# A change to a kernel

A Trainium2 kernel in raw Bass. Each change is traced through the code before it is run; then its result is given, and at the end why.

## The inputs

From the reference program:

~~~python
kernel_name = 'mk_xattn_ffn_d4_seqx_r8_612d60'
~~~

The reference program's inputs, by name, type and shape:

~~~text
x: float32 [8, 128, 128]
ctx_1024: float32 [8, 128, 128]
L0_xattn_wq_w: float32 [128, 128]
L0_xattn_wq_b: float32 [128]
L0_xattn_wk_w: float32 [128, 128]
L0_xattn_wk_b: float32 [128]
L0_xattn_wv_w: float32 [128, 128]
L0_xattn_wv_b: float32 [128]
L0_xattn_wo_w: float32 [128, 128]
L0_xattn_wo_b: float32 [128]
L0_ffn_Wg: float32 [128, 8]
L0_ffn_gamma: float32 [8, 128]
L0_ffn_beta: float32 [8, 128]
L0_ffn_W1: float32 [8, 128, 512]
L0_ffn_b1: float32 [8, 512]
L0_ffn_W2: float32 [8, 512, 128]
L0_ffn_b2: float32 [8, 128]
L1_xattn_Wk: float32 [128, 128]
L1_xattn_bk: float32 [128]
L1_xattn_Wv: float32 [128, 128]
L1_xattn_bv: float32 [128]
L1_xattn_Wq: float32 [16, 128, 128]
L1_xattn_bq: float32 [16, 128]
L1_xattn_Wo: float32 [2048, 128]
L1_xattn_bo: float32 [128]
L1_xattn_Wg: float32 [128, 512]
L1_xattn_bg: float32 [512]
L1_xattn_Wl: float32 [128, 512]
L1_xattn_bl: float32 [512]
L1_xattn_Wm: float32 [512, 128]
L1_xattn_bm: float32 [128]
L1_xattn_g1: float32 [128]
L1_xattn_b1: float32 [128]
L1_xattn_g2: float32 [128]
L1_xattn_b2: float32 [128]
L1_ffn_Wg: float32 [128, 16]
L1_ffn_bg: float32 [16]
L1_ffn_bias: float32 [16]
L1_ffn_W1: float32 [16, 128, 256]
L1_ffn_b1: float32 [16, 256]
L1_ffn_W2: float32 [16, 256, 128]
L1_ffn_b2: float32 [16, 128]
L2_xattn_Wq: float32 [128, 128]
L2_xattn_bq: float32 [128]
L2_xattn_Wk: float32 [128, 128]
L2_xattn_bk: float32 [128]
L2_xattn_Wv: float32 [128, 128]
L2_xattn_bv: float32 [128]
L2_xattn_Wo: float32 [128, 128]
L2_xattn_bo: float32 [128]
L2_ffn_router_w: float32 [8, 128]
L2_ffn_w_gate: float32 [8, 128, 512]
L2_ffn_w_up: float32 [8, 128, 512]
L2_ffn_w_down: float32 [8, 512, 128]
L3_xattn_w_sim: float32 [384]
L3_xattn_b_sim: float32 [1]
L3_xattn_W_qv: float32 [512, 128]
L3_xattn_b_qv: float32 [128]
L3_ffn_router_w: float32 [8, 128]
L3_ffn_router_b: float32 [8]
L3_ffn_w1: float32 [8, 128, 512]
L3_ffn_b1: float32 [8, 512]
L3_ffn_w2: float32 [8, 512, 128]
L3_ffn_b2: float32 [8, 128]
L3_ffn_gamma: float32 [128]
L3_ffn_beta: float32 [128]
~~~

## The kernel

This version passes the check below. Parts that the changes do not touch are left out, as marked.

~~~python
import concourse.bass as bass
from concourse import mybir
from contextlib import ExitStack
NB, P, D = 8, 128, 128
T = NB * P
H = 16
DH = D // H
E0, F0 = 8, 512
E1, F1 = 16, 256
E2, F2 = 8, 512
F3 = 512
FM = 512
# ... lines 13 to 17 left out
    at = 0
# ... lines 19 to 37 left out
def pipelined(eng, order, groups, iterations, close):
    for stage, n, back in stages(order, groups, True, False):
        stage(0, n)
    close()
    if iterations > 1:
        with eng.Fori(1, iterations) as it:
            for stage, n, back in stages(order, groups, True, True):
                stage(it - back, n)
            close()
    for stage, n, back in stages(order, groups, False, True):
        stage(iterations - 1, n)
    close()
class Steps:
    def __init__(self, eng, sem):
        self.eng, self.sem, self.n = eng, sem, 0
    def one(self):
        self.n += 1
        return 1
    def close(self):
        if self.n:
            self.eng.wait_ge(self.sem, self.n)
            self.eng.sem_inc(self.sem, -self.n)
            self.n = 0
def build(nc, x_in, ctx_in, ctxT_in, cols_in, rows_in, sq_in, w0_in, w1q_in, w1o_in, w1m_in, w1_in,
# ... lines 62 to 69 left out
    with ctx:
        def sb(name, shape, dt=F32):
            return ctx.enter_context(nc.sbuf_tensor(name, shape, dt))
        def sem(name):
            return ctx.enter_context(nc.semaphore(name))
        x = sb("x_tok", [P, NB, D])
        xn = sb("xn_tok", [P, NB, D])
        xnT = sb("xn_feat", [D, T])
        ctxT = sb("ctx_feat", [D, T])
        kT = sb("keys_feat", [D, T])
        qT = sb("queries_feat", [D, T])
        iv = sb("values_ctx", [P, NB, D])
        mv = sb("values_state", [P, NB, D])
        xm = iv
        ctx_tok = mv
        att = sb("att_tok", [P, NB, D])
# ... lines 86 to 105 left out
        qmk = part(2, t=P)
# ... lines 107 to 121 left out
        in_hi = sb("input_hi", [D, 2, T], F32R)
# ... lines 123 to 126 left out
        wq1 = sb("wq1", [D, H, D])
        wo1 = sb("wo1", [D, H, D])
        headsT_hi, headsT_lo, headsT_hi32 = h_hi[:, 4:6, :], h_lo[:, 4:6, :], h_hi32[:, 4:6, :]
        wq_hi = (in_hi[:, 1, :], w_hi[:, 1, :])
        wq_lo = (in_lo[:, 1, :], w_lo[:, 1, :])
        wo_hi = (w2_hi[:, :, :].rearrange("p a t -> p (a t)"), h_hi[:, 6:8, :].rearrange("p a t -> p (a t)"))
        wo_lo = (w2_lo[:, :, :].rearrange("p a t -> p (a t)"), h_lo[:, 6:8, :].rearrange("p a t -> p (a t)"))
# ... lines 134 to 140 left out
        ones = sb("ones", [P, 1])
        neg_half = sb("neg_half", [P, NB])
        expert_no = sb("expert_number", [P, E1])
        stats = sb("stats", [P, NB, 6])
        mean_var = sb("mean_var", [P, NB, 2])
        var_eps = sb("var_eps", [P, NB])
        rstd = sb("rstd", [P, NB])
# ... lines 148 to 180 left out
        def col(name, i=0, n=1):
            at = COLS[name][0] + i
            return cols[:, bass.ds(at, n)] if not isinstance(at, int) else cols[:, at:at + n]
        def row(name):
            at, n = ROWS[name]
            return rows[:, at:at + n]
        def row_b(name):
            return row(name)[:, None, :].broadcast_to([P, NB, D])
        def w(name, i=0, n=None):
            at, size = SQS[name]
            return sq[:, at + i:at + i + (n or size)]
        banks = [ctx.enter_context(nc.psum_tensor(f"banks{i}", [P, 2, 512], F32)) for i in range(4)]
        bank = [banks[i // 2][:, i % 2, :] for i in range(8)]
        def b4(i):
            return bank[i][:, :].rearrange("p (a b) -> p a b", a=4)
# ... lines 196 to 214 left out
        var_ready = sem("var_ready")
        rstd_ready = sem("rstd_ready")
        norm_tok_ready = sem("norm_tok_ready")
        transposed = sem("transposed")
        feat_ready = sem("feat_ready")
        feat_ready_dve = sem("feat_ready_dve")
        projected = sem("projected")
        qkv_ready = sem("qkv_ready")
# ... lines 223 to 225 left out
        scores_done = sem("scores_done")
        neg_max_ready = sem("neg_max_ready")
        probs_ready = sem("probs_ready")
        probsT_done = sem("probsT_done")
        probsT_done_b = sem("probsT_done_b")
        inverse_wide_ready = sem("inverse_wide_ready")
        probsT_ready = sem("probsT_ready")
# ... lines 233 to 244 left out
        v_free = sem("v_free")
        v_ready = sem("v_ready")
# ... lines 247 to 261 stand in the diff
        wo_done = sem("wo_done")
        wo_free = sem("wo_free")
# ... lines 264 to 274 left out
        input_hi_ready = sem("input_hi_ready")
        w_in_ready = [sem("w_in_ready0"), sem("w_in_ready1")]
        w_in_free = [sem("w_in_free0"), sem("w_in_free1")]
        w_out_free = [sem("w_out_free0"), sem("w_out_free1")]
        y_done = sem("y_done")
# ... lines 280 to 288 stand in the diff
        y_copied = sem("y_copied")
        y_turned = sem("y_turned")
        y_read = sem("y_read")
# ... lines 292 to 428 left out
        def halves(eng, order, f, close, between={}, before_last=None, after_first=None):
# ... lines 430 to 534 left out
        def _(pool):
# ... lines 536 to 566 left out
            def inverse_roots(halves=(0, 1)):
                for half in halves:
                    four = slice(4 * half, 4 * half + 4)
                    pool.wait_ge(var_ready, 1)
                    pool.sem_inc(var_ready, -1)
                    pool.tensor_tensor(rstd[:, four], var_eps[:, four], neg_half[:, four], ALU.pow)\
                        .then_inc(rstd_ready, 1)
# ... lines 574 to 654 left out
            def mixed(f):
# ... lines 656 to 677 left out
                def scale(s, fc):
                    e, half, h = s // 2, s % 2, h_full[:, f.slot(s, fc), :]
                    pool.wait_ge(cw_wide_loaded[e % 2], f.wide_count(e))
                    pool.wait_ge(first_ready, f.first_count(s, fc))
                    pool.tensor_tensor(h, h, cw_wide[:, e % 2, half * 512:(half + 1) * 512], ALU.mult)\
                        .then_inc(scaled_ready, 1)
# ... lines 684 to 701 left out
            def mlp_rows():
                pool.wait_ge(rows_wanted, 1)
                pool.sem_inc(rows_wanted, -1)
                pool.tensor_tensor(mv[:, :, :], xm[:, :, :], row_b("bm1"), ALU.add).then_inc(rows_added, 1)
                pool.tensor_tensor(x[:, :, :], x[:, :, :], row_b("be2"), ALU.add).then_inc(rows_added, 1)
# ... lines 707 to 711 left out
            def low_heads(raw, hi, lo, k, count):
                pool.wait_ge(attn_rounded, count)
                pool.tensor_tensor(lo[k], head_group(raw, k), hi[k].bitcast(F32), ALU.subtract)\
                    .then_inc(attn_split, 1)
# ... lines 716 to 740 stand in the diff
                def mlp_weights(it, n):
                    part = slice(512 * (n // 2 % 2), 512 * (n // 2 % 2) + 512)
# ... lines 743 to 750 left out
                    else:
                        pool.wait_ge(st.sem, st.n)
                        pool.tensor_tensor(w_lo[:, 0, part], w_in[:, part], w_hi[:, 0, part], ALU.subtract)\
                            .then_inc(st.sem, st.one())
                    if n == 18:
# ... lines 756 to 767 stand in the diff
            inverse_roots()
            narrow_attention(False)
            split_weights(ffn0, 0)
# ... lines 771 to 779 stand in the diff
            inverse_roots((0, 0, 1, 1))
            split_weights(ffn1, 0)
            mixed(ffn1)
            inverse_roots()
# ... lines 784 to 792 left out
        def _(act):
            st = Steps(act, act_steps)
            def evacuate_transposed(dst, also=(), split=False, at=0):
                for half in range(2):
                    act.wait_ge(transposed, 1)
                    act.sem_inc(transposed, -1)
                    tokens = slice(half * 512, (half + 1) * 512)
                    act.activation(dst[:, tokens], bank[at + half][:, :], ACT.Copy).then_inc(st.sem, st.one())
                    if split:
# ... lines 802 to 804 left out
                        act.sem_inc(input_hi_ready, 1)
                act.wait_ge(st.sem, st.n)
                act.sem_inc(feat_ready, 1)
# ... lines 808 to 810 left out
            def enter_halves(f):
                def take(half):
                    act.wait_ge(transposed, 1)
                    act.sem_inc(transposed, -1)
                    tokens = slice(half * 512, (half + 1) * 512)
                    source = bank[f.entry_bank(half)][:, :]
                    act.activation(in_hi[:, 0, tokens], source, ACT.Copy).then_inc(st.sem, st.one())
                    act.activation(xnT[:, tokens], source, ACT.Copy).then_inc(st.sem, st.one())
                    act.wait_ge(st.sem, st.n)
                    act.sem_inc(input_hi_ready, 1)
                    act.sem_inc(feat_ready, 1)
                take(0)
                return take
            def narrow_attention(prune):
                def exps(it, n):
                    act.wait_ge(neg_max_ready, 1)
                    act.sem_inc(neg_max_ready, -1)
                    for i in range(8):
                        h = 8 * (n % 2) + i
                        act.activation(prob[:, n // 2 % 2, h, :], b8(n % 3)[:, i, :], ACT.Exp,
                                       bias=neg_max8[:, n % 4, i:i + 1],
# ... lines 832 to 835 left out
                    if not prune:
                        act.sem_inc(probs_ready, 1)
                def copy_first(it, n):
                    act.wait_ge(probsT_done, 1)
                    act.sem_inc(probsT_done, -1)
# ... lines 841 to 846 left out
                if prune:
                    pipelined(act, [(exps, range(UNITS), 1), (copy_first, range(UNITS), 3)], UNITS, 1, st.close)
                else:
                    pipelined(act, [(exps, range(UNITS), 1)], UNITS, 1, st.close)
            def round_heads():
                act.wait_ge(w1_attn_loaded, 32)
# ... lines 853 to 903 stand in the diff
                act.activation(gap_exp[:, :], gap[:, :], ACT.Exp).then_inc(gap_exp_ready, 1)
# ... lines 905 to 920 left out
            def mixed(f):
# ... lines 922 to 930 left out
                def high_part(s, fc):
                    j = f.slot(s, fc)
                    act.wait_ge(weighted_ready, f.weighted_count(s, fc))
                    if f.gated:
                        act.activation(h_hi[:, j, :], bank[f.up_bank(s, fc)][:, :], ACT.Copy).then_inc(hi_ready, 1)
# ... lines 936 to 993 left out
                for half in range(2):
                    act.wait_ge(outputs_done, f.outputs_count(f.steps - 2 + half))
                    act.activation(y_feat[:, 4 * half:4 * half + 4, :], b4(f.sums[half]), ACT.Copy)\
                        .then_inc(sums_ready, 1)
            act.wait_ge(cols_loaded, 16)
            evacuate_transposed(xnT)
            narrow_attention(False)
            evacuate_transposed(xnT)
# ... lines 1002 to 1016 stand in the diff
            evacuate_transposed(xnT)
            narrow_attention(True)
            mixed(ffn2)
            evacuate_transposed(xnT, also=[feat_ready_dve])
            for g in range(2):
                act.wait_ge(x3_neg, 1)
                act.sem_inc(x3_neg, -1)
                for i in range(4):
                    b = 4 * g + i
                    act.activation(prob[:, 0, b, :], b4(g)[:, i, :], ACT.Exp,
                                   bias=neg_max[:, g, i:i + 1], accum_out=z[:, 0, b:b + 1])\
# ... lines 1028 to 1038 left out
        def _(pe):
            def mm(o, l, rh, start=True, stop=True, **kw):
                return pe.matmul(o, l, rh, start=start, stop=stop, **kw)
            def transpose_half(half, src, at):
                pe.wait_ge(norm_tok_ready, 1)
                pe.sem_inc(norm_tok_ready, -1)
                for i in range(4):
                    t = pe.transpose(b4(at)[:, i, :], src[:, 4 * half + i, :], ident[:, :])
                t.then_inc(transposed, 1)
            def transpose_tiles(src):
                for half in range(2):
                    transpose_half(half, src, half)
            def project(weight, src, at, halves=(0, 1), done=projected):
# ... lines 1052 to 1059 stand in the diff
            def split_products(o, left, right, start, stop):
                mm(o, left(LOW), right(HIGH), start=start, stop=False)
                mm(o, left(HIGH), right(LOW), start=False, stop=False)
                return mm(o, left(HIGH), right(HIGH), start=False, stop=stop)
            def narrow_attention(prune):
                def scores(it, n):
# ... lines 1066 to 1077 left out
                    m.then_inc(scores_done, 1)
                def turn(it, n):
                    pe.wait_ge(probs_ready, 1)
                    pe.sem_inc(probs_ready, -1)
# ... lines 1082 to 1095 left out
                def values(it, n):
                    pe.wait_ge(probsT_ready, 2)
                    pe.sem_inc(probsT_ready, -2)
# ... lines 1099 to 1108 left out
                def turn_sums(it, n):
# ... lines 1110 to 1152 left out
            def wide_attention():
                def queries(it, n):
                    h, tokens = n % 16, slice(n // 16 * 512, n // 16 * 512 + 512)
# ... lines 1156 to 1249 stand in the diff
                m.then_inc(router_done, 1)
            def turn_weights(experts):
# ... lines 1252 to 1269 left out
            def ffn(f, b2=None, source=None, router=None):
                def hidden(i, n):
# ... lines 1272 to 1285 left out
                    tokens = slice(half * 512, (half + 1) * 512)
                    for fc in range(f.FC):
# ... lines 1288 to 1291 left out
                        elif f.gated and (begun or fc == 3):
                            pe.wait_ge(h_ready, f.FC + (fc == 3) if begun else 1)
                        at_bank = f.hidden_bank(n, fc)
                        m = split_products(bank[at_bank][:, :],
                                           lambda part: f.w1((w_lo, w_hi)[part], sub, fc),
# ... lines 1297 to 1304 stand in the diff
                                               True, True)
                        m.then_inc(h_done, 1)
                def output(i, n):
# ... lines 1308 to 1315 left out
                    for t in range(4):
                        tokens = slice(t * P, (t + 1) * P)
# ... lines 1318 to 1324 left out
                def routing():
                    if source is not None:
                        pe.wait_ge(feat_ready, 2)
                        pe.sem_inc(feat_ready, -2)
# ... lines 1329 to 1336 left out
            def mixed(f, b2, source, router):
                def hidden(s):
# ... lines 1339 to 1349 left out
                    tokens = slice(half * 512, (half + 1) * 512)
# ... lines 1351 to 1412 left out
                def output(s):
# ... lines 1414 to 1466 left out
            pe.wait_ge(feat_ready, 1)
            pe.sem_inc(feat_ready, -1)
            project(w("wq0"), xnT, 6)
            pe.wait_ge(qkv_ready, 1)
            pe.sem_inc(qkv_ready, -1)
# ... lines 1472 to 1474 left out
            pe.wait_ge(feat_ready, 1)
            pe.sem_inc(feat_ready, -1)
            transpose_tiles(att)
            pe.wait_ge(feat_ready, 1)
            pe.sem_inc(feat_ready, -1)
            ffn(ffn0, b2_0, None, w("r0"))
            pe.wait_ge(sq_rest_loaded, 16)
# ... lines 1482 to 1492 stand in the diff
            wide_attention()
            ffn(mlp1, None, iv)
            mixed(ffn1, b2_1, xn, w("r1"))
            project(w("wk2"), ctxT, 2)
            project_tok(w("wv2"), ctxT, 4)
            transpose_tiles(xn)
            pe.wait_ge(feat_ready, 1)
            pe.sem_inc(feat_ready, -1)
            project(w("wq2"), xnT, 6)
            pe.wait_ge(qkv_ready, 1)
            pe.sem_inc(qkv_ready, -1)
# ... lines 1504 to 1507 left out
            pe.wait_ge(feat_ready, 1)
            pe.sem_inc(feat_ready, -1)
# ... lines 1510 to 1557 left out
        def _(dve):
            st = Steps(dve, dve_steps)
            def norm_stats(half, src, eps):
                batches = range(4 * half, 4 * half + 4)
                four = slice(4 * half, 4 * half + 4)
                dve.wait_ge(st.sem, st.n)
                for b in batches:
                    dve.bn_stats(stats[:, b, :], src[:, b, :]).then_inc(st.sem, st.one())
                dve.wait_ge(st.sem, st.n)
                for b in batches:
                    dve.bn_aggr(mean_var[:, b, :], stats[:, b, :]).then_inc(st.sem, st.one())
                dve.wait_ge(st.sem, st.n)
                dve.tensor_scalar(var_eps[:, four], mean_var[:, four, 1], eps, None, ALU.add)\
                    .then_inc(st.sem, st.one())
                dve.wait_ge(st.sem, st.n)
                dve.sem_inc(var_ready, 1)
            def norm_apply(half, src, dst, give=None, gamma=None, shift=None, meanwhile=None):
                batches = range(4 * half, 4 * half + 4)
                if gamma:
                    for b in batches:
                        dve.scalar_tensor_tensor(src[:, b, :], src[:, b, :], mean_var[:, b, 0:1],
                                                 row(gamma), ALU.subtract, ALU.mult)\
                            .then_inc(st.sem, st.one())
                    dve.wait_ge(st.sem, st.n)
                if meanwhile:
                    meanwhile()
                dve.wait_ge(rstd_ready, 1)
                dve.sem_inc(rstd_ready, -1)
                for b in batches:
                    if gamma:
                        dve.scalar_tensor_tensor(dst[:, b, :], src[:, b, :], rstd[:, b:b + 1], shift(b),
                                                 ALU.mult, ALU.add).then_inc(st.sem, st.one())
                    else:
                        dve.tensor_scalar(dst[:, b, :], src[:, b, :], mean_var[:, b, 0:1], rstd[:, b:b + 1],
                                          ALU.subtract, ALU.mult).then_inc(st.sem, st.one())
                dve.wait_ge(st.sem, st.n)
                if give:
                    dve.sem_inc(give, 1)
# ... lines 1596 to 1622 left out
            def copy_values(dst, at, bias):
                for half in range(2):
                    dve.wait_ge(projected, 1)
                    dve.sem_inc(projected, -1)
                    dve.tensor_tensor(dst[:, 4 * half:4 * half + 4, :], b4(at + half),
                                      row(bias)[:, None, :].broadcast_to([P, 4, D]), ALU.add)\
                        .then_inc(st.sem, st.one())
            def narrow_attention(prune):
# ... lines 1631 to 1707 left out
                def keep_values(it, n):
# ... lines 1709 to 1712 left out
                    dve.tensor_tensor(v_kept[:, :, :, :].rearrange("p b h c -> p (b h) c"),
                                      v_wide[:, :, :, :].rearrange("p b h c -> p (b h) c"),
                                      bank[7][:, 0:2 * H][:, :, None].broadcast_to([P, 2 * H, 32]),
                                      ALU.mult).then_inc(st.sem, st.one())
# ... lines 1717 to 1732 left out
            def attention_output():
                dve.wait_ge(x_bias_ready, 1)
                dve.sem_inc(x_bias_ready, -1)
                for half in range(2):
# ... lines 1737 to 1739 left out
                    dve.tensor_tensor(part, part, b4(2 + half), ALU.add).then_inc(st.sem, st.one())
                    norm_stats(half, x, 1e-5)
            def mlp_norm(half, *args):
# ... lines 1743 to 1770 stand in the diff
                    dve.wait_ge(st.sem, st.n)
                    dve.tensor_tensor(m, m, own, ALU.max).then_inc(st.sem, st.one())
                    dve.wait_ge(st.sem, st.n)
# ... lines 1774 to 1786 stand in the diff
                        .then_inc(st.sem, st.one())
                    dve.wait_ge(st.sem, st.n)
# ... lines 1789 to 1828 stand in the diff
                lg = logits[:, :, 0:experts]
# ... lines 1830 to 1852 left out
                dve.tensor_scalar(w_a[:, :], gap_exp[:, :], 1.0, None, ALU.add).then_inc(st.sem, st.one())
# ... lines 1854 to 1856 left out
                dve.tensor_tensor(w_b[:, :], w_a[:, :], gap_exp[:, :], ALU.mult).then_inc(st.sem, st.one())
# ... lines 1858 to 1891 left out
            def split_input(half):
                tokens = slice(half * 512, (half + 1) * 512)
                dve.wait_ge(input_hi_ready, 1)
                dve.sem_inc(input_hi_ready, -1)
                dve.tensor_tensor(in_lo[:, 0, tokens], xnT[:, tokens], in_hi[:, 0, tokens],
                                  ALU.subtract).then_inc(input_ready, 1)
            def scaled_input(e, sub):
                for half in range(2):
                    tokens = slice(half * 512, (half + 1) * 512)
# ... lines 1901 to 1906 left out
            def ffn(f, finish, between={}, before_last=None):
# ... lines 1908 to 1922 left out
                def output(i, n):
# ... lines 1924 to 2009 left out
            def residual_into(dst):
                def finish(e, n, ps):
                    part = dst[:, 4 * n:4 * n + 4, :]
                    dve.tensor_tensor(part, part, ps, ALU.add).then_inc(st.sem, st.one())
# ... lines 2014 to 2027 left out
            dve.sem_inc(qkv_ready, 1)
# ... lines 2029 to 2039 left out
            def weights0():
                route(E0, [], give=[cw_ready])
                dve.tensor_tensor(cw_sum[:, :], w_a[:, :], w_b[:, :], ALU.add).then_inc(st.sem, st.one())
                dve.wait_ge(st.sem, st.n)
                for b in range(NB):
                    dve.scalar_tensor_tensor(x[:, b, :], xn[:, b, :], cw_sum[:, b:b + 1], x[:, b, :],
                                             ALU.mult, ALU.add).then_inc(st.sem, st.one())
                dve.wait_ge(st.sem, st.n)
            def last_half():
                add_biases()
                norm_stats(0, x, 1e-5)
            ffn(ffn0, combine, {0: weights0, 2: lambda: copy_weights(E0)}, last_half)
            dve.wait_ge(input_ready, 2)
# ... lines 2053 to 2063 stand in the diff
            def block_norm(half):
                norm_half(half, mv, x, 1e-6, None, "g2", x_of)
                if half == 1:
                    split_input(0)
                norm_half(half, x, xn, 1e-5, norm_tok_ready)
# ... lines 2069 to 2086 left out
            dve.sem_inc(qkv_ready, 1)
# ... lines 2088 to 2114 left out
            for g in range(2):
                dve.wait_ge(x3_sims, 1)
                dve.sem_inc(x3_sims, -1)
                four = slice(4 * g, 4 * g + 4)
# ... lines 2119 to 2124 left out
            for g in range(2):
                dve.wait_ge(x3_exp, 1)
                dve.sem_inc(x3_exp, -1)
                four = slice(4 * g, 4 * g + 4)
# ... lines 2129 to 2249 left out
~~~

## The check

Each version is built for the chip and then run in the instruction-level simulator with its race detector on. The run must end, and the outputs must be finite and agree with the reference within bounds. A version can fail by a data race, a semaphore race, a deadlock, NaN or inf, wrong values, a read of memory that it has not written, or a refusal by the build. The simulator fills memory that was never written with NaN and refuses most reads of bytes that still belong to an earlier tile.

## Change 1, to the kernel above

~~~diff
--- before.py
+++ after.py
@@ -247,15 +247,16 @@
         probsT_copied = sem("probsT_copied")
         y_attn_done = sem("y_attn_done")
         heads_q_done = sem("heads_q_done")
-        q_free = sem("q_free")
         qh_ready = sem("qh_ready")
-        qh_ready_pool = sem("qh_ready_pool")
+        wide_scores_done = sem("wide_scores_done")
+        wide_max_ready = sem("wide_max_ready")
+        wide_probs_ready = sem("wide_probs_ready")
+        wide_probsT_done = sem("wide_probsT_done")
+        wide_probsT_ready = sem("wide_probsT_ready")
         qmk_ready = sem("qmk_ready")
-        probs_ready_dve = sem("probs_ready_dve")
         self_w_ready = sem("self_w_ready")
         mva_ready = sem("mva_ready")
         pv_done = sem("pv_done")
-        own_free = sem("own_free")
         heads_ready = sem("heads_ready")
         headsT_done = sem("headsT_done")
         headsT_ready = sem("headsT_ready")
@@ -280,9 +281,7 @@
         y_free = sem("y_free")
         projected_act = sem("projected_act")
         keys_ready = sem("keys_ready")
-        state_keys_ready = sem("state_keys_ready")
         state_values_ready = sem("state_values_ready")
-        state_values_read = sem("state_values_read")
         attn_rounded = sem("attn_rounded")
         attn_split = sem("attn_split")
         headsT_hi_ready = sem("headsT_hi_ready")
@@ -716,25 +715,21 @@
             def wide_attention():
                 def self_products(it, n):
                     if n % 16 == 0:
-                        pool.wait_ge(state_keys_ready, 1)
-                        pool.sem_inc(state_keys_ready, -1)
-                    pool.wait_ge(qh_ready_pool, 1)
-                    pool.sem_inc(qh_ready_pool, -1)
+                        pool.wait_ge(keys_ready, 3 + n // 16)
+                    pool.wait_ge(qh_ready, n + 1)
                     tok = slice(n // 16 * 512, n // 16 * 512 + 512)
                     pool.tensor_tensor(scratch[:, 2 + n % 2, :], scratch[:, n % 2, :], qT[:, tok], ALU.mult)\
                         .then_inc(qmk_ready, 1)
                 def self_values(it, n):
-                    if n == 0:
-                        pool.wait_ge(state_values_ready, 1)
-                        pool.sem_inc(state_values_ready, -1)
-                    pool.wait_ge(self_w_ready, 1)
-                    pool.sem_inc(self_w_ready, -1)
+                    if n % 16 == 0:
+                        pool.wait_ge(state_values_ready, 1 + n // 16)
+                    pool.wait_ge(self_w_ready, n + 1)
                     four = slice(n // 16 * 4, n // 16 * 4 + 4)
                     pool.tensor_tensor(mva[:, n % 2, :, :], mv[:, four, :],
                                        self_w[:, n % 2, :, None].broadcast_to([P, 4, D]), ALU.mult)\
                         .then_inc(mva_ready, 1)
                 def add_row(it, n):
-                    four = slice(0, 4) if n == 6 else slice(4, 8)
+                    four = slice(0, 4) if n == 9 else slice(4, 8)
                     pool.tensor_tensor(xn[:, four, :], xn[:, four, :],
                                        row("bo1")[:, None, :].broadcast_to([P, 4, D]), ALU.add)\
                         .then_inc(x_bias_ready, 1)
@@ -756,12 +751,12 @@
                         pool.wait_ge(st.sem, st.n)
                         pool.sem_inc(w_in_ready[0], 1)
                         pool.sem_inc(w_loaded_free, 1)
-                pipelined(pool, [(lambda it, n: inverse_roots((0,)), (15,), 8), (self_values, range(32), 2),
-                                 (self_products, range(32), 0),
-                                 (lambda it, n: low_heads(wq1, wq_hi, wq_lo, 1, 2), (1,), 0),
-                                 (lambda it, n: low_heads(wo1, wo_hi, wo_lo, 0, 3), (2,), 0),
-                                 (lambda it, n: low_heads(wo1, wo_hi, wo_lo, 1, 4), (4,), 0),
-                                 (add_row, (6, 8), 0), (mlp_weights, (12, 14, 16, 18), 0)],
+                pipelined(pool, [(lambda it, n: inverse_roots((0,)), (15,), 11), (self_values, range(32), 4),
+                                 (self_products, range(32), 1),
+                                 (lambda it, n: low_heads(wo1, wo_hi, wo_lo, 0, 3), (3,), 0),
+                                 (lambda it, n: low_heads(wq1, wq_hi, wq_lo, 1, 2), (5,), 0),
+                                 (lambda it, n: low_heads(wo1, wo_hi, wo_lo, 1, 4), (7,), 0),
+                                 (add_row, (9, 11), 0), (mlp_weights, (12, 14, 16, 18), 0)],
                           32, 1, st.close)
             for sub in range(2):
                 pool.sem_inc(w_in_free[sub], 1)
@@ -771,9 +766,8 @@
             inverse_roots()
             inverse_roots()
             split_other_experts(ffn0)
-            inverse_roots((0,))
             low_heads(wq1, wq_hi, wq_lo, 0, 1)
-            inverse_roots((1,))
+            inverse_roots()
             wide_attention()
             inverse_roots((1,))
             mlp_rows()
@@ -853,51 +847,45 @@
                 for raw, hi in ((wq1, wq_hi), (wo1, wo_hi)):
                     for k in range(2):
                         act.activation(hi[k], head_group(raw, k), ACT.Copy).then_inc(attn_rounded, 1)
-            def evacuate_keys(dst, at):
+            def evacuate_context_keys():
                 for half in range(2):
-                    act.wait_ge(projected_act, 1)
-                    act.sem_inc(projected_act, -1)
-                    act.activation(dst[:, half * 512:(half + 1) * 512], bank[at + half][:, :], ACT.Identity,
-                                   bias=col("bk1")).then_inc(st.sem, st.one())
-            def take_tokens(at):
-                for half in range(2):
-                    act.wait_ge(transposed, 1)
-                    act.sem_inc(transposed, -1)
-                    tokens = slice(half * 512, (half + 1) * 512)
-                    for dst in (in_hi[:, 0, tokens], xnT[:, tokens]):
-                        act.activation(dst, bank[at + half][:, :], ACT.Copy).then_inc(st.sem, st.one())
-                    act.wait_ge(st.sem, st.n)
-                    act.sem_inc(input_hi_ready, 1)
-                    act.sem_inc(feat_ready, 1)
+                    act.wait_ge(projected_act, half + 1)
+                    act.activation(kT[:, half * 512:(half + 1) * 512], bank[2 + half][:, :], ACT.Identity,
+                                   bias=col("bk1")).then_inc(keys_ready, 1)
+            def evacuate_state_keys(it, half):
+                act.wait_ge(projected_act, half + 3)
+                act.activation(qT[:, half * 512:(half + 1) * 512], bank[2 + half][:, :], ACT.Identity,
+                               bias=col("bk1")).then_inc(keys_ready, 1)
+            def take_tokens(it, half):
+                act.wait_ge(transposed, 1)
+                act.sem_inc(transposed, -1)
+                tokens = slice(half * 512, (half + 1) * 512)
+                act.activation(xnT[:, tokens], bank[4 + half][:, :], ACT.Copy).then_inc(feat_ready, 1)
+                act.activation(in_hi[:, 0, tokens], bank[4 + half][:, :], ACT.Copy)\
+                    .then_inc(input_hi_ready, 1)
             def wide_attention():
                 def copy_probsT(it, n):
-                    act.wait_ge(probsT_done, 1)
-                    act.sem_inc(probsT_done, -1)
+                    act.wait_ge(wide_probsT_done, n + 1)
                     act.activation(probT[:, 0, 4 * (n % 2):4 * (n % 2) + 4, :], b4(3), ACT.Copy)\
-                        .then_inc(probsT_ready, 1)
+                        .then_inc(wide_probsT_ready, 1)
                 def round_headsT(it, n):
-                    act.wait_ge(headsT_done, 1)
-                    act.sem_inc(headsT_done, -1)
+                    act.wait_ge(headsT_done, n + 1)
                     act.activation(headsT_hi[:, n % 2, :], bank[5][:, :], ACT.Copy).then_inc(headsT_hi_ready, 1)
                 def copy_sums(it, n):
-                    act.wait_ge(wo_done, 1)
-                    act.sem_inc(wo_done, -1)
+                    act.wait_ge(wo_done, 1 + n // 16)
                     act.activation(y_wide, bank[6][:, :], ACT.Copy).then_inc(y_copied, 1)
                 def exps(it, n):
-                    act.wait_ge(neg_max_ready, 1)
-                    act.sem_inc(neg_max_ready, -1)
+                    act.wait_ge(wide_max_ready, n + 1)
                     for i in range(4):
                         act.activation(prob[:, 0, 4 * (n % 2) + i, :], b4(1 + n % 2)[:, i, :],
                                        ACT.Exp, bias=neg_max[:, n % 8, i:i + 1], scale=SC1,
                                        accum_out=z[:, 0, 4 * (n % 2) + i:4 * (n % 2) + i + 1])\
-                            .then_inc(st.sem, st.one())
+                            .then_inc(wide_probs_ready, 1)
                     act.activation(self_exp[:, n % 2, :], self_arg[:, n % 2, :], ACT.Exp)\
-                        .then_inc(st.sem, st.one())
-                    act.wait_ge(st.sem, st.n)
-                    act.sem_inc(probs_ready, 1)
-                    act.sem_inc(probs_ready_dve, 1)
-                pipelined(act, [(round_headsT, range(32), 5), (copy_probsT, range(32), 3),
-                                (copy_sums, (15, 31), 6), (exps, range(32), 1)], 32, 1, st.close)
+                        .then_inc(wide_probs_ready, 1)
+                pipelined(act, [(take_tokens, (1,), 0), (evacuate_state_keys, (1,), 0),
+                                (round_headsT, range(32), 5), (copy_probsT, range(32), 3),
+                                (exps, range(32), 2), (copy_sums, (15, 31), 6)], 32, 1, st.close)
             def router_exp():
                 act.wait_ge(gap_ready, 1)
                 act.sem_inc(gap_ready, -1)
@@ -1002,15 +990,9 @@
             evacuate_transposed(kT, also=[feat_ready_dve])
             ffn(ffn0, False)
             round_heads()
-            evacuate_keys(kT, 2)
-            act.wait_ge(st.sem, st.n)
-            act.sem_inc(keys_ready, 1)
-            take_tokens(4)
-            evacuate_keys(qT, 2)
-            act.wait_ge(st.sem, st.n)
-            act.sem_inc(state_keys_ready, 2)
-            act.sem_inc(keys_ready, 1)
-            st.close()
+            evacuate_context_keys()
+            take_tokens(0, 0)
+            evacuate_state_keys(0, 0)
             wide_attention()
             ffn(mlp1)
             mixed(ffn1)
@@ -1052,8 +1034,8 @@
                 for half in halves:
                     mm(bank[at + half][:, :], weight, src[:, half * 512:(half + 1) * 512])\
                         .then_inc(done, 1)
-            def project_tok(weight, src, at):
-                for b in range(NB):
+            def project_tok(weight, src, at, halves=(0, 1)):
+                for b in range(4 * halves[0], 4 * halves[-1] + 4):
                     m = mm(b4(at + b // 4)[:, b % 4, :], src[:, b * P:(b + 1) * P], weight)
                     if b % 4 == 3:
                         m.then_inc(projected, 1)
@@ -1156,94 +1138,77 @@
                     if n % 16 == 0:
                         pe.wait_ge(input_ready, 1)
                         pe.sem_inc(input_ready, -1)
-                    if n in (0, 8):
-                        pe.wait_ge(attn_split, 1 + n // 8)
-                    pe.wait_ge(q_free, 1)
-                    pe.sem_inc(q_free, -1)
+                    if n == 0:
+                        pe.wait_ge(attn_split, 1)
+                    elif n == 8:
+                        pe.wait_ge(attn_split, 3)
                     split_products(bank[0][:, :], lambda part: head_part((wq_lo, wq_hi)[part], h),
                                    lambda part: (in_lo, in_hi)[part][:, 0, tokens], True, True)\
                         .then_inc(heads_q_done, 1)
+                def turn_state(it, n):
+                    transpose_half(1, xn, 5)
                 def state_rest(it, n):
                     pe.wait_ge(feat_ready, 1)
                     pe.sem_inc(feat_ready, -1)
                     project(w("wk1"), xnT, 2, (1,), projected_act)
-                    project_tok(w("wv1"), xnT, 4)
+                    project_tok(w("wv1"), xnT, 4, (0,))
+                    pe.wait_ge(keys_ready, 4)
+                    project_tok(w("wv1"), xnT, 4, (1,))
+                def self_scores(it, n):
+                    if n > 0:
+                        pe.wait_ge(wide_max_ready, n)
+                    pe.wait_ge(qmk_ready, n + 1)
+                    for i in range(4):
+                        at = 4 * (n % 2) + i
+                        m = mm(bank[7][:, at:at + 1], qmk[:, n % 2, i, :], ones[:, :])
+                    m.then_inc(wide_scores_done, 1)
                 def scores(it, n):
-                    if n == 0:
-                        pe.wait_ge(qkv_ready, 1)
-                        pe.sem_inc(qkv_ready, -1)
-                    if n == 1:
-                        pe.wait_ge(keys_ready, 1)
-                        pe.sem_inc(keys_ready, -1)
-                    pe.wait_ge(qh_ready, 1)
-                    pe.sem_inc(qh_ready, -1)
+                    pe.wait_ge(qh_ready, n + 1)
                     for i in range(4):
                         b = n // 16 * 4 + i
                         mm(b4(1 + n % 2)[:, i, :], qh[:, n % 2, i, :], kT[:, b * P:(b + 1) * P])
-                    pe.wait_ge(qmk_ready, 1)
-                    pe.sem_inc(qmk_ready, -1)
-                    pe.wait_ge(own_free, 1)
-                    pe.sem_inc(own_free, -1)
-                    for i in range(4):
-                        at = 4 * (n % 2) + i
-                        m = mm(bank[7][:, at:at + 1], qmk[:, n % 2, i, :], ones[:, :])
-                    m.then_inc(scores_done, 1)
                 def turn(it, n):
-                    pe.wait_ge(probs_ready, 1)
-                    pe.sem_inc(probs_ready, -1)
+                    pe.wait_ge(wide_probs_ready, 5 * (n + 1))
                     if n == 20:
                         pe.wait_ge(y_read, 1)
-                        pe.sem_inc(y_read, -1)
                     for i in range(4):
                         t = pe.transpose(b4(3)[:, i, :], prob[:, 0, 4 * (n % 2) + i, :], ident[:, :])
-                    t.then_inc(probsT_done, 1)
+                    t.then_inc(wide_probsT_done, 1)
                 def values(it, n):
                     if n == 0:
-                        pe.wait_ge(state_values_read, 1)
-                        pe.sem_inc(state_values_read, -1)
-                    else:
-                        pe.wait_ge(heads_ready, 1)
-                    pe.wait_ge(probsT_ready, 1)
-                    pe.sem_inc(probsT_ready, -1)
+                        pe.wait_ge(state_values_ready, 2)
+                    pe.wait_ge(wide_probsT_ready, n + 1)
                     for i in range(4):
                         m = mm(b4(4)[:, i, :], probT[:, 0, 4 * (n % 2) + i, :], iv[:, n // 16 * 4 + i, :])
                     m.then_inc(pv_done, 1)
                 def turn_heads(it, n):
-                    pe.wait_ge(heads_ready, 1)
-                    pe.sem_inc(heads_ready, -1)
-                    if n > 0:
-                        pe.wait_ge(headsT_ready, 1)
+                    pe.wait_ge(heads_ready, 4 * (n + 1))
                     for i in range(4):
                         t = pe.transpose(b4(5)[:, i, :], heads[:, n % 2, i, :], ident[:, :])
                     t.then_inc(headsT_done, 1)
                 def output(it, n):
                     h = n % 16
-                    pe.wait_ge(headsT_ready, 1)
-                    pe.sem_inc(headsT_ready, -1)
-                    if n in (0, 8):
-                        pe.wait_ge(attn_split, 3 + n // 8)
-                    if n == 16:
+                    if n == 0:
+                        pe.wait_ge(attn_split, 2)
+                    elif n == 8:
+                        pe.wait_ge(attn_split, 4)
+                    elif n == 16:
                         pe.wait_ge(y_copied, 1)
+                    pe.wait_ge(headsT_ready, n + 1)
                     m = split_products(bank[6][:, :], lambda part: head_part((wo_lo, wo_hi)[part], h),
                                        lambda part: (headsT_lo, headsT_hi)[part][:, n % 2, :],
                                        h == 0, h == H - 1)
                     if h == H - 1:
                         m.then_inc(wo_done, 1)
                 def turn_sums(it, n):
-                    pe.wait_ge(y_copied, 1)
-                    pe.sem_inc(y_copied, -1)
+                    pe.wait_ge(y_copied, 1 + n // 16)
                     for i in range(4):
                         t = pe.transpose(b4(3)[:, i, :], y_wide[:, i * P:(i + 1) * P], ident[:, :])
                     t.then_inc(y_turned, 1)
-                pe.sem_inc(q_free, 1)
-                pipelined(pe, [(queries, range(32), 0), (state_rest, (0,), 0), (scores, range(32), 1),
-                               (output, range(32), 6), (values, range(32), 3), (turn_sums, (15, 31), 7),
-                               (turn_heads, range(32), 4), (turn, range(32), 2)],
-                          32, 1, lambda: None)
-                pe.wait_ge(q_free, 1)
-                pe.sem_inc(q_free, -1)
-                pe.wait_ge(own_free, 1)
-                pe.sem_inc(own_free, -1)
+                pipelined(pe, [(queries, range(32), 0), (turn_state, (0,), 0), (self_scores, range(32), 1),
+                               (output, range(32), 6), (turn_heads, range(32), 4), (values, range(32), 3),
+                               (turn_sums, (15, 31), 7), (turn, range(32), 2), (scores, range(32), 0),
+                               (state_rest, (0,), 1)], 32, 1, lambda: None)
             def route(weight, experts, src, at=7):
                 for b in range(NB):
                     m = mm(bank[at][:, b * experts:(b + 1) * experts], src[:, b * P:(b + 1) * P], weight)
@@ -1297,8 +1262,7 @@
                                            lambda part: (in_lo, in_hi)[part][:, at, tokens], True, True)
                         if f.gated:
                             if not begun and fc == 0:
-                                pe.wait_ge(y_read, 1)
-                                pe.sem_inc(y_read, -1)
+                                pe.wait_ge(y_read, 2)
                             m = split_products(bank[3 + at_bank][:, :],
                                                lambda part: f.up((w_lo, w_hi)[part], sub, fc),
                                                lambda part: (in_lo, in_hi)[part][:, at, tokens],
@@ -1482,11 +1446,10 @@
             project(w("wk1"), ctxT, 2, (0, 1), projected_act)
             pe.wait_ge(y_free, 4)
             pe.sem_inc(y_free, -4)
+            project_tok(w("wv1"), ctxT, 6, (0,))
             transpose_half(0, xn, 4)
-            project_tok(w("wv1"), ctxT, 6)
-            transpose_half(1, xn, 5)
-            pe.wait_ge(keys_ready, 1)
-            pe.sem_inc(keys_ready, -1)
+            project_tok(w("wv1"), ctxT, 6, (1,))
+            pe.wait_ge(keys_ready, 2)
             pe.wait_ge(feat_ready, 1)
             pe.sem_inc(feat_ready, -1)
             project(w("wk1"), xnT, 2, (0,), projected_act)
@@ -1743,28 +1706,24 @@
                 norm_half(half, att, xm, 1e-6, norm_tok_ready, "g1", lambda b: row("be1"), *args)
             def wide_attention():
                 def queries(it, n):
-                    dve.wait_ge(heads_q_done, 1)
-                    dve.sem_inc(heads_q_done, -1)
+                    dve.wait_ge(heads_q_done, n + 1)
                     dve.tensor_scalar(scratch[:, n % 2, :], bank[0][:, :], col("bq1", n % 16), None, ALU.add)\
-                        .then_inc(st.sem, st.one())
-                    dve.wait_ge(st.sem, st.n)
-                    dve.sem_inc(qh_ready, 1)
-                    dve.sem_inc(qh_ready_pool, 1)
-                    dve.sem_inc(q_free, 1)
+                        .then_inc(qh_ready, 1)
                 def state_values(it, n):
-                    copy_values(mv, 4, "bv1")
-                    dve.wait_ge(st.sem, st.n)
-                    dve.sem_inc(state_values_ready, 1)
-                    dve.sem_inc(state_values_read, 1)
+                    for half in range(2):
+                        dve.wait_ge(projected, 1)
+                        dve.sem_inc(projected, -1)
+                        dve.tensor_tensor(mv[:, 4 * half:4 * half + 4, :], b4(4 + half),
+                                          row("bv1")[:, None, :].broadcast_to([P, 4, D]), ALU.add)\
+                            .then_inc(state_values_ready, 1)
+                def second_tokens(it, n):
                     split_input(1)
                 def low_headsT(it, n):
-                    dve.wait_ge(headsT_hi_ready, 1)
-                    dve.sem_inc(headsT_hi_ready, -1)
+                    dve.wait_ge(headsT_hi_ready, n + 1)
                     dve.tensor_tensor(headsT_lo[:, n % 2, :], bank[5][:, :], headsT_hi32[:, n % 2, :],
                                       ALU.subtract).then_inc(headsT_ready, 1)
                 def maxima(it, n):
-                    dve.wait_ge(scores_done, 1)
-                    dve.sem_inc(scores_done, -1)
+                    dve.wait_ge(wide_scores_done, n + 1)
                     own = bank[7][:, 4 * (n % 2):4 * (n % 2) + 4]
                     m = row_max[:, n % 2, :]
                     dve.tensor_reduce(m, b4(1 + n % 2), X_AX, ALU.max).then_inc(st.sem, st.one())
@@ -1774,13 +1733,9 @@
                     dve.tensor_scalar(neg_max[:, n % 8, :], m, -SC1, None, ALU.mult).then_inc(st.sem, st.one())
                     dve.wait_ge(st.sem, st.n)
                     dve.scalar_tensor_tensor(self_arg[:, n % 2, :], own, SC1, neg_max[:, n % 8, :],
-                                             ALU.mult, ALU.add).then_inc(st.sem, st.one())
-                    dve.wait_ge(st.sem, st.n)
-                    dve.sem_inc(neg_max_ready, 1)
-                    dve.sem_inc(own_free, 1)
+                                             ALU.mult, ALU.add).then_inc(wide_max_ready, 1)
                 def weights(it, n):
-                    dve.wait_ge(probs_ready_dve, 1)
-                    dve.sem_inc(probs_ready_dve, -1)
+                    dve.wait_ge(wide_probs_ready, 5 * (n + 1))
                     four = slice(4 * (n % 2), 4 * (n % 2) + 4)
                     total, inv = z[:, 1, four], r[:, 0, 4 * (n % 4):4 * (n % 4) + 4]
                     dve.tensor_tensor(total, z[:, 0, four], self_exp[:, n % 2, :], ALU.add)\
@@ -1789,40 +1744,55 @@
                     dve.reciprocal(inv, total).then_inc(st.sem, st.one())
                     dve.wait_ge(st.sem, st.n)
                     dve.tensor_tensor(self_w[:, n % 2, :], self_exp[:, n % 2, :], inv, ALU.mult)\
-                        .then_inc(st.sem, st.one())
-                    dve.wait_ge(st.sem, st.n)
-                    dve.sem_inc(self_w_ready, 1)
+                        .then_inc(self_w_ready, 1)
                 def heads_out(it, n):
-                    dve.wait_ge(pv_done, 1)
-                    dve.sem_inc(pv_done, -1)
-                    dve.wait_ge(mva_ready, 1)
-                    dve.sem_inc(mva_ready, -1)
+                    dve.wait_ge(mva_ready, n + 1)
+                    dve.wait_ge(pv_done, n + 1)
                     for i in range(4):
                         dve.scalar_tensor_tensor(heads[:, n % 2, i, :], b4(4)[:, i, :],
                                                  r[:, 0, 4 * (n % 4) + i:4 * (n % 4) + i + 1],
                                                  mva[:, n % 2, i, :], ALU.mult, ALU.add)\
-                            .then_inc(st.sem, st.one())
-                    dve.wait_ge(st.sem, st.n)
-                    dve.sem_inc(heads_ready, 1)
+                            .then_inc(heads_ready, 1)
                 def residual(it, n):
                     four = slice(n // 16 * 4, n // 16 * 4 + 4)
                     if n == 15:
                         dve.wait_ge(x_bias_ready, 2)
                         dve.sem_inc(x_bias_ready, -2)
-                    dve.wait_ge(y_turned, 1)
-                    dve.sem_inc(y_turned, -1)
-                    dve.tensor_tensor(att[:, four, :], xn[:, four, :], b4(3), ALU.add)\
-                        .then_inc(st.sem, st.one())
-                    dve.wait_ge(st.sem, st.n)
-                    dve.sem_inc(y_read, 1)
+                    dve.wait_ge(y_turned, 1 + n // 16)
+                    dve.tensor_tensor(att[:, four, :], xn[:, four, :], b4(3), ALU.add).then_inc(y_read, 1)
+                def statistics(it, b):
+                    dve.wait_ge(y_read, 1)
+                    for i in (b, b + 1):
+                        dve.bn_stats(stats[:, i, :], att[:, i, :]).then_inc(st.sem, st.one())
+                def variance(it, n):
+                    dve.wait_ge(st.sem, st.n)
+                    for b in range(4):
+                        dve.bn_aggr(mean_var[:, b, :], stats[:, b, :]).then_inc(st.sem, st.one())
+                    dve.wait_ge(st.sem, st.n)
+                    dve.tensor_scalar(var_eps[:, 0:4], mean_var[:, 0:4, 1], 1e-6, None, ALU.add)\
+                        .then_inc(var_ready, 1)
+                def centre(it, b):
+                    dve.wait_ge(st.sem, st.n)
+                    for i in (b, b + 1):
+                        dve.scalar_tensor_tensor(att[:, i, :], att[:, i, :], mean_var[:, i, 0:1], row("g1"),
+                                                 ALU.subtract, ALU.mult).then_inc(st.sem, st.one())
+                def scale(it, b):
+                    dve.wait_ge(st.sem, st.n)
+                    if b == 0:
+                        dve.wait_ge(rstd_ready, 1)
+                        dve.sem_inc(rstd_ready, -1)
+                    for i in (b, b + 1):
+                        dve.scalar_tensor_tensor(xm[:, i, :], att[:, i, :], rstd[:, i:i + 1], row("be1"),
+                                                 ALU.mult, ALU.add).then_inc(st.sem, st.one())
+                    if b == 2:
+                        dve.wait_ge(st.sem, st.n)
+                        dve.sem_inc(norm_tok_ready, 1)
                 st.close()
-                dve.sem_inc(own_free, 1)
-                pipelined(dve, [(heads_out, range(32), 4), (queries, range(32), 0), (state_values, (0,), 0),
-                                (low_headsT, range(32), 5), (weights, range(32), 2), (maxima, range(32), 1),
-                                (residual, (15, 31), 7),
-                                (lambda it, n: norm_stats(0, att, 1e-6), (15,), 8),
-                                (lambda it, n: norm_apply(0, att, xm, norm_tok_ready, "g1", lambda b: row("be1")),
-                                 (15,), 9)], 32, 1, st.close)
+                pipelined(dve, [(low_headsT, range(32), 5), (heads_out, range(32), 4), (weights, range(32), 3),
+                                (queries, range(32), 0), (state_values, (0,), 2), (maxima, range(32), 1),
+                                (second_tokens, (0,), 2), (residual, (15, 31), 7),
+                                (statistics, (0, 2), 23), (variance, (0,), 26), (centre, (0, 2), 27),
+                                (scale, (0, 2), 30)], 32, 1, st.close)
             def route(experts, biases, give=(), at=7):
                 dve.wait_ge(router_done, 1)
                 dve.sem_inc(router_done, -1)
@@ -2053,11 +2023,9 @@
             dve.sem_inc(input_ready, -2)
             norm_apply(0, x, xn, norm_tok_ready)
             norm_stats(1, x, 1e-5)
+            split_input(0)
             norm_apply(1, x, xn, norm_tok_ready)
-            split_input(0)
             copy_values(iv, 6, "bv1")
-            dve.wait_ge(st.sem, st.n)
-            dve.sem_inc(qkv_ready, 1)
             wide_attention()
             mlp_norm(1, lambda: split_input(0))
             dve.sem_inc(rows_wanted, 1)
~~~

### Trace

**Step 1. The diff, hunk by hunk.**
- Semaphores: `q_free`, `qh_ready_pool`, `probs_ready_dve`, `own_free`, `state_keys_ready` and `state_values_read` go. `wide_scores_done`, `wide_max_ready`, `wide_probs_ready`, `wide_probsT_done` and `wide_probsT_ready` come, used as running counts.
- Pool stages: `self_products` goes to back 1, `self_values` from 2 to 4, `inverse_roots((0,))` at n=15 from back 8 to 11. The low parts become wo0 (3), wq1 (5), wo1 (7), and `add_row` uses (9, 11).
- Pool main: `low_heads(wq1, ..., 0, 1)` comes before a full `inverse_roots()`.
- ACT: context keys, state keys and tokens are split, with the second halves at step 1. `exps` goes to back 2.
- PE: `project_tok` takes halves. `turn_state`, `self_scores` (back 1) and `scores` (back 0) are split. Waits in `turn_heads`, `output`, `values` and `ffn` (`y_read` 2) change.
- DVE: `heads_out` is at back 4, `weights` at 3, `low_headsT` first. The norm of half 0 becomes `statistics` (0,2)/23, `variance` 0/26, `centre` (0,2)/27 and `scale` (0,2)/30. `split_input(0)` moves earlier.

**Step 2. Stage placement.**
The body of `stages` is left out. The uses fix its reading: stage n with a given back runs at step n+back, in list order within a step. PE's `queries` n and `scores` n share step n, and `scores` waits `qh_ready, n + 1`, which DVE gives only after `heads_q_done` n+1. So `queries` must come first, as it does in the list.

**Step 3. Opening on PE: banks 2 to 5.**
Can `scores(1)` overwrite bank 2 while ACT still reads the state keys there? PE at step 1 runs `queries(1)`, `self_scores(0)`, `scores(1)`, `state_rest`. `self_scores(0)` waits `qmk_ready` 1, and Pool's `self_products(0)` first waits `keys_ready, 3`, which ACT gives after reading bank 2. That is ordered.
Bank 3 takes half 1 of the keys in `state_rest`. `pe.wait_ge(keys_ready, 4)` stands there before `turn(0)` at step 2.
Bank 4 gets values half 0. ACT's read of it was waited on by `split_input(0)` before `input_ready` reached PE.
Bank 5 gets half 1 after `keys_ready` 4, later in ACT's queue than `take_tokens(1)`.
`split_input` reads `xnT` on `input_hi_ready` alone. The `xnT` copy is the earlier ACT instruction, and the Trainium skill calls that queue strict FIFO. The skill does not explicitly say that a later ACT completion proves an earlier one, so this remains a small doubt.

**Step 4. Steady-state buffers.**
Bank 0: `queries(n)` follows `scores(n-1)`, which waited `qh_ready` n.
Banks 1 and 2: `scores(n)` follows `turn(n-2)` in the same step, which waited `5 * (n - 1)` on `wide_probs_ready`. Five increments come per `exps`, so all four exponentials of n-2 are finished.
Bank 7: `self_scores(n)` waits `wide_max_ready, n`, which is set by the last instruction of `maxima(n-1)`.
`qmk`: Pool's write n needs `qh_ready` n+1, hence PE `queries(n)` at step n, after `self_scores(n-2)` at step n-1.
Bank 3: `turn(n)` follows `values(n-1)`, which waited `wide_probsT_ready, n`. `turn(20)` at step 22 waits `y_read` 1, from `residual(15)` at DVE step 22.
Bank 5: the old `headsT_ready` wait in `turn_heads` is gone. It needs `heads_ready` 4(n+1), and DVE now issues `low_headsT(n-1)` ahead of `heads_out(n)` in step n+4.
Bank 4: `values(n)` at step n+3 follows `turn_heads(n-1)`, which waited for all four reads.

**Step 5. Split counts.**
`attn_rounded` runs wq0=1, wq1=2, wo0=3, wo1=4, matching the counts in the `low_heads` calls. `attn_split` then rises for wq0, wo0, wq1, wo1. PE waits 1 (query 0), 2 (output 0), 3 (query 8) and 4 (output 8). These agree.
Moving `low_heads` ahead of both inverse roots makes Pool wait only for ACT's rounding after `ffn0`. Nothing printed makes that rounding wait for the new DVE norm.

**Step 6. First trips of Pool against DVE.**
Pool `self_values(0)` is at step 4 and waits `self_w_ready` 1, from DVE `weights(0)` at step 3. DVE `heads_out(0)` at step 4 waits `mva_ready` 1. The order holds, but without slack: Pool's stage n and DVE's consumer of it both sit at back 4.
A middle trip, step 20: Pool runs `self_values(16)` after `state_values_ready` 2, and DVE `heads_out(16)` takes `mva_ready` 17. It progresses.

**Step 7. The norm of half 0.**
Does Pool's root stage block something that DVE needs first?
- Pool list: `(lambda it, n: inverse_roots((0,)), (15,), 11), (self_values, range(32), 4)`. The root is at 15+11 = step 26, and `self_values` there is n=22. The root comes first and does `pool.wait_ge(var_ready, 1)`.
- `var_ready` for this half is given by `variance`, (0,) at back 26, so DVE step 26.
- DVE at step 26 runs `low_headsT(21)`, `heads_out(22)`, `weights(23)`, `queries(26)`, `maxima(25)`, then `variance(0)`.
- `heads_out(22)` starts with `dve.wait_ge(mva_ready, n + 1)`, that is 23.
- Pool before step 26 has finished `self_values` up to 21, at step 25. So `mva_ready` is 22, and the 23rd increment is behind the root in Pool's queue.

Pool waits for `var_ready` from DVE's `variance(0)`. DVE waits for `mva_ready` 23 from Pool's `self_values(22)`. Each producer sits behind the other's wait.

**Step 8. Can anything break the cycle?**
A spare `var_ready` would. The printed producers are `norm_stats`, one per half, and `variance`. `inverse_roots` subtracts one per half, and the Pool main hunk keeps one root for each half. The before version had root and `norm_stats` both at 23, with `self_values` at back 2: Pool had already done `self_values(20)` at step 22, and DVE's `heads_out(19)` needed only 20. That slack is what the change removes. `mva_ready` has no other producer in the printed lines.

**Step 9. The tail.**
`centre` at 27 and 29, and `scale` at 30 and 32, wait on `st` before using `mean_var` and the centred `att`. They are never reached.

**Step 10. Weighing.**
The Pool and DVE cycle at step 26 does not depend on timing, provided the list order within a step is as Step 2 infers. The completion-order doubt of Step 3 is only possible and ranks lower. The forecast is a hang in the wide attention, with Pool at `var_ready` and DVE at `mva_ready` 23.

Verdict before the run: it deadlocks (chance of passing: 6 in 100).

### Result

The version deadlocked.

~~~text
DeadlockException: Deadlock detected!
simulate(): machine quiescent with 54 timeline(s) still parked — deadlock:
  core 0 I-116: parked on SemWait { wait: SyncWait { sync_type: semaphore, id: 185, ant_name: Some("w_out_free0"), wait_mode: sem_ge_imm, wait_value: Some(1), wait_reg: None }, receive_overhead_ns: 0 }
  core 0 I-2062: parked on SemWait { wait: SyncWait { sync_type: semaphore, id: 165, ant_name: Some("headsT_done"), wait_mode: sem_ge_imm, wait_value: Some(23), wait_reg: None }, receive_overhead_ns: 8 }
  core 0 I-5098: parked on SemWait { wait: SyncWait { sync_type: semaphore, id: 160, ant_name: Some("qmk_ready"), wait_mode: sem_ge_imm, wait_value: Some(26), wait_reg: None }, receive_overhead_ns: 29 }
[cut]
~~~

## Trying a fix

Step 7 found this. `headsT_done` 23 parks `round_headsT(22)` behind the missing `heads_out(22)`. `qmk_ready` 26 parks `self_scores(25)` behind Pool's root. The message is cut before Pool and DVE. The root must follow Pool's whole step 26; back 12 does that and keeps DVE's new norm stages.

~~~diff
--- before.py
+++ after.py
@@ -752,5 +752,5 @@
                         pool.sem_inc(w_in_ready[0], 1)
                         pool.sem_inc(w_loaded_free, 1)
-                pipelined(pool, [(lambda it, n: inverse_roots((0,)), (15,), 11), (self_values, range(32), 4),
+                pipelined(pool, [(lambda it, n: inverse_roots((0,)), (15,), 12), (self_values, range(32), 4),
                                  (self_products, range(32), 1),
                                  (lambda it, n: low_heads(wo1, wo_hi, wo_lo, 0, 3), (3,), 0),
~~~

Pool now issues `self_values(22)` and `self_products(25)` before the root at step 27. DVE's step 26 can thus pass `heads_out(22)` and `maxima(25)` and reach `variance`. The root then feeds `scale` at step 30, and no DVE stage before it needs `rstd_ready`. The remaining risk is a race that the hang hid, such as one in left-out lines; it weighs less. Chance of passing: 86 in 100.

The patched version failed with a data race.

~~~text
RaceCondition: Single-core race (core 0)
READ(att_tok) without proper synchronization with prior op WRITE(att_tok) which is DVE instruction #793, but this READ is only synchronized with DVE instructions through #792.
Prior Instruction I-9579 : DVE TensorTensor wait:S[y_turned]>=2 out=[dt.float32@att_tok_set+512:[[1024, 128], [1, 512]]] in=[dt.float32@xn_tok_set+512:[[1024, 128], [1, 512]], dt.float32@banks1_set+512:[[1024, 128], [1, 512]]] op=AluOpType.add  update:S[y_read]++1
Current Instruction I-9583 : DVE BNStats wait:S[dve_steps]>=0 out=[dt.float32@stats_set+24:[[48, 128], [1, 6]]] in=[dt.float32@att_tok_set+512:[[1024, 128], [1, 128]]]  update:S[dve_steps]++1
~~~

### A second try, on top of the first

The first cause stands: the hang is gone, and a race that it hid now shows. Prior I-9579 is `residual(31)`, waiting `y_turned` 2, writing `att_tok` at +512, blocks 4 to 7, and raising `y_read`. Current I-9583 is `bn_stats` of block 4, reached through `mlp_norm(1, ...)`. It waits only `dve_steps` 0, so it is ordered through DVE #792, not #793. The change took `residual` off `st` and removed its wait, so `close()` and the wait in `norm_stats` no longer cover the add. `statistics` waits `y_read` 1 for half 0; half 1 lacks its counterpart. `y_read` counts both adds and is no longer lowered in printed lines, so a repair needs a wait for 2 before `mlp_norm(1, ...)`. The other printed DVE reads of DVE results retain waits.

~~~diff
--- before.py
+++ after.py
@@ -2028,4 +2028,5 @@
             copy_values(iv, 6, "bv1")
             wide_attention()
+            dve.wait_ge(y_read, 2)
             mlp_norm(1, lambda: split_input(0))
             dve.sem_inc(rows_wanted, 1)
~~~

The wait counts the completion of `residual(31)`, which DVE issued earlier, so `att` half 1 is complete before `bn_stats`. It adds no cycle: that add needs only `y_turned` 2 and earlier work. No printed line raises `y_read` beyond 2 or lowers it, and PE's wait for 2 stays valid. A race in later or left-out code could still show, for example in the entry to `mlp1`, but the printed bank handovers there are covered. Chance of passing: 86 in 100.

The patched version passed the check.

The pass confirms both edits together; no run tested the wait for `y_read` 2 without back 12, and the patched version was not run on a chip. The patch cures both faults and gives up no part of the change; by the printed order the root could also stay at back 11, last in Pool's list, but that was not run. "behind the missing `heads_out(22)`" skips the nearer block, parked `self_scores(25)`. "reached through `mlp_norm(1, ...)`" rests on the left-out body of `norm_half`.

## Why change 1 failed

The first rule comes from the code: each engine runs its `pipelined` list in order, so a wait holds everything queued behind it. Before the change, the Pool products that DVE needed ahead of its statistics stood before the root in Pool's queue.

A chip would hang too (not run): the loop needs no particular timing, and the Trainium skill's "Debugging Trainium Hangs" names unsatisfiable semaphore waits as a cause of hangs.

The second rule is that a later DVE instruction that reads a DVE result must be ordered after its completion by a wait or an explicit drain, the wait on that result's own count or on one that implies it. The Trainium skill's "VectorE: DVE Perf Modes" says that the pipeline drain does not make such a read safe. Before the change, `residual` ended with a wait on `st.sem`, which protected `att` for both halves.

The trace in hindsight. Steps 7 and 8 decided the hang, and they hold. Step 7 closed one loop and left out the second: `maxima(25)` needs `self_scores(25)`, which needs the blocked `self_products(25)`.

Step 1 puts the second halves of the context keys at step 1 as well, which is false: `evacuate_context_keys()` takes both halves before the pipeline, and only the tokens and the state keys have their second half there. The verdict does not rest on it.

Step 2 inferred the unseen body of `stages`; the printed semaphore counts fit that reading.

Step 9, on the tail, looked at `centre` and `scale` but not at the norm of half 1 after the pipeline, where the race stood once the hang was gone.

Step 3's completion-order doubt concerns early steps; the check raised no objection in the patched version, which settles nothing for a chip.

To carry over. When stages of an in-order software pipeline are moved on two engines, compute for each cross-engine wait the step and the place within the step of both sides, and check that nothing its producer needs is queued behind the wait. When an instruction is moved to another semaphore, find every later reader of its result, on the same engine too, and check that each is still ordered after it, by a wait that counts it or by one that implies it, or, on the same engine, by an explicit drain.
